# A change to a kernel

A Trainium2 kernel in raw Bass. Each change is traced through the code before it is run; then its result is given, and at the end why.

## The inputs

From the reference program:

~~~python
kernel_name = 'mk_adaln_d1_jaxref_r8_92ca05'
_drawn_inputs = setup_inputs
def setup_inputs(seed: int=0):
    np.random.seed(seed)
    _w = jnp.asarray
    def _L0_attn_setup():
        import jax, jax.numpy as jnp
        import numpy as np
        D_MODEL = 128
        NUM_HEADS = 16
        HEAD_DIM = D_MODEL // NUM_HEADS
        key = jax.random.key(seed)
        ks = jax.random.split(key, 5)
        B, S = (1, 512)
        scale = 0.02
        return {'x': jax.random.normal(ks[0], (B, S, D_MODEL), dtype=jnp.float32), 'w_q': jax.random.normal(ks[1], (D_MODEL, D_MODEL), dtype=jnp.float32) * scale, 'w_k': jax.random.normal(ks[2], (D_MODEL, D_MODEL), dtype=jnp.float32) * scale, 'w_v': jax.random.normal(ks[3], (D_MODEL, D_MODEL), dtype=jnp.float32) * scale, 'w_o': jax.random.normal(ks[4], (D_MODEL, D_MODEL), dtype=jnp.float32) * scale}
    _L0_attn_in = _L0_attn_setup()
    def _L0_ffn_setup():
        import jax, jax.numpy as jnp
        import numpy as np
        SL, BS, HS, FF, E, TOPK = (256, 2, 128, 512, 8, 2)
        key = jax.random.key(seed)
        ks = jax.random.split(key, 6)
        T = SL * BS
        x = jax.random.normal(ks[0], (SL, BS, HS), jnp.float32)
        scores = jax.random.uniform(ks[1], (T, E), jnp.float32)
        expert_weights = jax.random.uniform(ks[2], (T, TOPK), jnp.float32)
        expert_indices = jax.random.randint(ks[3], (T, TOPK), 0, E, jnp.int32)
        w1 = jax.random.normal(ks[4], (E, HS, FF), jnp.float32) * (1.0 / np.sqrt(HS))
        w2 = jax.random.normal(ks[5], (E, FF, HS), jnp.float32) * (1.0 / np.sqrt(FF))
        bias = jnp.zeros((HS,), jnp.float32)
        return dict(x=x, scores=scores, expert_weights=expert_weights, expert_indices=expert_indices, w1=w1, w2=w2, bias=bias)
    _L0_ffn_in = _L0_ffn_setup()
    _L0_c = _w((lambda *s: np.random.randn(*s).astype(np.float32) * 0.05)(2, 128))
    _L0_wmod = _w((lambda *s: np.random.randn(*s).astype(np.float32) * 0.05)(128, 6 * 128) * 128 ** (-0.5))
    _d = {'L0_attn_x': _L0_attn_in['x'], 'L0_attn_w_q': _L0_attn_in['w_q'], 'L0_attn_w_k': _L0_attn_in['w_k'], 'L0_attn_w_v': _L0_attn_in['w_v'], 'L0_attn_w_o': _L0_attn_in['w_o'], 'L0_ffn_scores': _L0_ffn_in['scores'], 'L0_ffn_expert_weights': _L0_ffn_in['expert_weights'], 'L0_ffn_expert_indices': _L0_ffn_in['expert_indices'], 'L0_ffn_w1': _L0_ffn_in['w1'], 'L0_ffn_w2': _L0_ffn_in['w2'], 'L0_ffn_bias': _L0_ffn_in['bias'], 'L0_c': _L0_c, 'L0_wmod': _L0_wmod}
    _x0 = _d['L0_attn_x']
    _d['L0_attn_x'] = jax.random.normal(jax.random.fold_in(jax.random.key(seed), 1), (2, 1024, 128), dtype=_x0.dtype)
    del _x0
    return _d
def setup_inputs(seed=0):
    import zlib
    import numpy as np
    out = dict(_drawn_inputs(seed))
    spreads = {'L0_ffn_bias': (0.0, 0.317)}
    factors = {'L0_attn_w_q': 8.0, 'L0_attn_w_k': 8.0, 'L0_attn_w_v': 8.0, 'L0_attn_w_o': 8.0}
    for name, (base, spread) in spreads.items():
        noise = np.random.default_rng([zlib.crc32(name.encode()), seed]).standard_normal(out[name].shape)
        drawn = base * np.exp(spread * noise) if base else spread * noise
        out[name] = jnp.asarray(drawn.astype(out[name].dtype))
    for name, factor in factors.items():
        out[name] = (out[name] * factor).astype(out[name].dtype)
    return out
~~~

## The kernel

This version passes the check below. Parts that the changes do not touch are left out, as marked.

~~~python
from contextlib import ExitStack
import concourse.bass as bass
from concourse import mybir
F32 = mybir.dt.float32
BF16 = mybir.dt.bfloat16
I32 = mybir.dt.int32
ALU = mybir.AluOpType
ACT = mybir.ActivationFunctionType
AX = mybir.AxisListType
P = 128
EPS = 1e-5
def adaln_block(nc, x, w_q, w_k, w_v, w_o, expert_weights, expert_indices, w1, w2, bias, c, wmod, out):
    B, S, D = x.shape
    H, HD = 16, 8
    assert D == P and H * HD == D
    T = B * S
    NT = T // P
    TB = S // P
    CH = 512
    NCH = T // CH
    CT = CH // P
    E, _, FF = w1.shape
    FT, TOPK = expert_indices.shape
# ... lines 24 to 26 left out
    TERMS = 6
    ROWS = TERMS * HD
    MROWS = 2
    HG = 64
    QH = 4
    G = B * H // QH
    HALVES = S // CH
    U = G * HALVES
    SLOTS = 4
    KT = S // P
    VC = HD + 1
# ... lines 38 to 40 left out
    PRING = 4
    ctx = ExitStack()
    with ctx:
        def sb(name, shape, dt=F32):
            return ctx.enter_context(nc.sbuf_tensor(name, shape, dt))
        def sem(name):
            return ctx.enter_context(nc.semaphore(name))
        q_rows = nc.dram_tensor("q_rows", [B * H, ROWS, S], BF16).ap()
        k_rows = nc.dram_tensor("k_rows", [B * H, ROWS, S], BF16).ap()
        gate_rows = nc.dram_tensor("gate_rows", [E, FT], F32).ap()
        x_sb = sb("x_sb", [P, NT, D])
        xn = sb("xn", [P, NT, D])
        h_t = sb("h_t", [P, T])
        w_nat = sb("w_nat", [P, 4, D])
        w_t = sb("w_t", [P, 3, D])
        wo_g = sb("wo_g", [P, B, D])
        wo_t = sb("wo_t", [P, B, D])
        wmod_sb = sb("wmod_sb", [P, 6 * D])
        c_sb = sb("c_sb", [B, D])
        c_t = sb("c_t", [P, 5, B])
        mod = sb("mod", [P, 6, B])
# ... lines 62 to 64 left out
        gbb = sb("gbb", [P, B])
        gbb_w = sb("gbb_w", [P, B, P])
        gbb_tok = sb("gbb_tok", [P, B, D])
        ident = sb("ident", [P, P])
        ident_b = sb("ident_b", [P, P], BF16)
        ones = sb("ones", [P, P])
        bn = sb("bn", [P, NT, 6])
        mv = sb("mv", [P, NT, 2])
        ve = sb("ve", [P, NT])
# ... lines 74 to 85 stand in the diff
        mrow_sb = [sb(f"mrow_sb{n}", [2 * MROWS, CH], BF16) for n in range(2)]
        probs = sb("probs", [P, PRING, QH, CH])
        o_sb = sb("o_sb", [P, CH])
        o_rec = sb("o_rec", [P, CT, QH])
        heads = sb("heads", [P, B, HALVES, CT, D])
        heads_t = sb("heads_t", [P, NCH, CH])
# ... lines 92 to 94 left out
        hit = sb("hit", [P, E, CT, TOPK])
        gate = sb("gate", [P, CT, E])
        gate_t = sb("gate_t", [E, FT])
        gate_b = sb("gate_b", [P, E, FT])
        h2_t = sb("h2_t", [P, FT])
        w1_sb = [sb(f"w1_sb{n}", [P, FF]) for n in range(2)]
        w2_sb = [sb(f"w2_sb{n}", [P, FB, D]) for n in range(2)]
# ... lines 102 to 119 stand in the diff
                 "w1_in0", "w1_in1", "w2_in0", "w2_in1", "ff1_mm", "gelu_done", "gated", "ff2_mm", "y_sb", "y_turned",
                 "y_added", "stored"]
# ... lines 122 to 127 stand in the diff
        x_rows = x.rearrange("b (t p) d -> p (b t) d", p=P)
# ... lines 129 to 134 stand in the diff
            unit = i * SLOTS + n // KT
            if n < 0 or (type(unit) is int and unit >= U):
                return None
            return unit, n // KT % SLOTS, n % KT
        def start_of(i, q, lead):
            found = stream(i, q, lead)
            return found if found is not None and found[2] == 0 else None
        def pipeline(eng, step):
            for q in range(-LEAD_ROW, 0):
                step(0, q)
            with eng.Fori(0, U // SLOTS - 1) as i:
                for q in range(STEPS):
# ... lines 147 to 157 stand in the diff
                eng.dma_start(k_buf[buf][HG * par:HG * par + ROWS, par::2, :], src).then_inc(k_in[buf], 16)
        def stage_values(eng, buf, g):
            eng.dma_start(v_st[:, buf, :, :, :], v_all[:, g, :, :, :]).then_inc(v_in[buf], 16)
        def send_max_rows(eng, v_next, buf, pair):
            eng.wait_ge(s["m_copied"], 2 * v_next - 1 + pair)
            for par in range(2):
                eng.dma_start(q_buf[buf][HG * par + ROWS:HG * par + ROWS + MROWS, pair, :],
                              mrow_sb[pair][MROWS * par:MROWS * par + MROWS, :]).then_inc(
                                  s["m_rows_b" if pair else "m_rows_a"], 16)
        @block.sync
        def _(sp):
            for n in range(NCH):
                sp.dma_start(x_sb[:, n * CT:(n + 1) * CT, :], x_rows[:, n * CT:(n + 1) * CT, :]).then_inc(x_in[n], 16)
                if n == 0:
                    sp.dma_start(wmod_sb[:, :], wmod).then_inc(s["wmod_in"], 16)
            ew_v = expert_weights.rearrange("(t p) k -> p t k", p=P)
# ... lines 174 to 210 stand in the diff
                    send_max_rows(sp, u + 1, t, 0)
# ... lines 212 to 217 stand in the diff
                    g = i * 2 + (q + LEAD_LOAD) // KT // 2
                    sp.wait_ge(s["col_mm"], (u - 3) * XB)
                    load_q(sp, t, g, t % 2)
# ... lines 221 to 224 left out
                if load and load[1] % 2 == 0 and not (type(load[0]) is int and load[0] < SLOTS):
                    u, t, _ = load
# ... lines 227 to 234 left out
            for n in range(1, NCH):
                sp.wait_ge(s["x1_made"], (n + 1) * CT)
                sp.dma_start(out_rows[:, n * CT:(n + 1) * CT, :], res[:, n * CT:(n + 1) * CT, :]).then_inc(s["stored"], 16)
            with sp.Fori(0, E // 2 - 1) as i:
# ... lines 239 to 242 left out
                    sp.dma_start(w2_sb[n][:, :, :], w2_v[:, i * 2 + n + 2, :, :]).then_inc(s[f"w2_in{n}"], 16)
            sp.wait_ge(s["y_added"], CT)
            sp.dma_start(out_rows[:, 0:CT, :], res[:, 0:CT, :]).then_inc(s["stored"], 16)
# ... lines 246 to 271 stand in the diff
                                   ALU.add).then_inc(s["max_split"], 1)
                pool.wait_ge(s["max_split"], 4 * v_next - 3 + 2 * pair)
                pool.tensor_tensor(mparts[:, pair, :, :, 1], negmax[:, pair, :, :], mparts[:, pair, :, :, 0],
                                   ALU.subtract).then_inc(s["max_split"], 1)
            def step(i, q):
                if start_of(i, q, LEAD_MA):
# ... lines 278 to 284 stand in the diff
            ac.dma_start(c_sb[:, :], c).then_inc(s["c_in"], 16)
            for n, w in enumerate((w_q, w_k, w_v, w_o)):
                ac.dma_start(w_nat[:, n, :], w).then_inc(s["wts_in"], 16)
            ac.dma_start(bias_sb[:, :], bias.rearrange("(p o) -> p o", o=1)).then_inc(s["small_in"], 16)
# ... lines 289 to 321 stand in the diff
            def copy_acc(u_next):
                ac.wait_ge(s["value_mm"], PRING + KT * u_next)
                ac.activation(o_sb[:, :], acc, ACT.Copy).then_inc(s["acc_copied"], 1)
            misc_b = misc.bitcast(BF16)[:, 0:CH]
            def step(i, q):
                now = stream(i, q, LEAD_COL)
                for j in range(QH):
                    if now:
                        u, _, kt = now
                        if j == 0:
                            ac.wait_ge(s["value_mm"], KT * u + kt + 1)
                        ac.wait_ge(s["col_mm"], XB * u + kt * QH + j + 1)
                        ac.activation(probs[:, kt % PRING, j, :], col_scores[j % 2], ACT.Exp,
                                      scale=SCALE).then_inc(s["exp_done"], 1)
                    if j == 0 and start_of(i, q, LEAD_ACC):
                        copy_acc(stream(i, q, LEAD_ACC)[0] + 1)
                if start_of(i, q, LEAD_MA):
# ... lines 339 to 344 stand in the diff
                ac.activation(heads_t[:, n, :], ps[:, 4 + n % 2, :], ACT.Copy).then_inc(s["hd_sb"], 1)
            ac.wait_ge(s["var2"], 1)
            ac.activation(sd[:, 0:CT], ve[:, 0:CT], ACT.Sqrt).then_inc(s["sd2"], 1)
            ac.wait_ge(s["xn2_turned"], 1)
            ac.activation(h2_t[:, :], ps[:, 6, :], ACT.Identity, bias=mod[:, 3, 0:1], scale=mod[:, 4, 0:1]).then_inc(s["h2_made"], 1)
            def gelus(i):
                for n in range(2 * FB):
# ... lines 352 to 354 left out
                    ac.activation(act[:, n % 2, :], ps[:, n % 2, :], ACT.Gelu).then_inc(s["gelu_done"], 1)
            with ac.Fori(0, E // 2) as i:
                gelus(i)
            ac.wait_ge(s["ff2_mm"], E * FB)
            ac.activation(y_t[:, :], ps[:, 2, :], ACT.Identity, bias=gbb[:, 0:1], scale=mod[:, 5, 0:1]).then_inc(s["y_sb"], 1)
# ... lines 360 to 369 stand in the diff
                v.wait_ge(chain_sem, count + 1)
                v.tensor_tensor(rs[:, 1, a:b], rs[:, 0, a:b], rs[:, 0, a:b], ALU.mult).then_inc(chain_sem, 1)
                v.wait_ge(chain_sem, count + 2)
                v.tensor_tensor(rs[:, 2, a:b], rs[:, 1, a:b], ve[:, a:b], ALU.mult).then_inc(chain_sem, 1)
                v.wait_ge(chain_sem, count + 3)
                v.tensor_scalar(rs[:, 1, a:b], rs[:, 2, a:b], -0.5, 1.5, ALU.mult, ALU.add).then_inc(chain_sem, 1)
# ... lines 376 to 412 stand in the diff
            v.wait_ge(s["gates_made"], 2)
            v.tensor_scalar(mag[:, :, :], mag[:, :, :], 0.25, None, ALU.max).then_inc(s["gates_made"], 1)
            v.wait_ge(s["gates_made"], 3)
            v.scalar_tensor_tensor(out=mod[:, 2:6:3, :], in0=sgn[:, :, :], scalar=-1.0, in1=mag[:, :, :],
                                   op0=ALU.add, op1=ALU.mult).then_inc(s["gates_made"], 1)
            v.wait_ge(s["gates_made"], 4)
            v.wait_ge(s["wts_in"], 64)
            for b in range(B):
                v.tensor_scalar(wo_g[:, b, :], w_nat[:, 3, :], mod[:, 2, b:b + 1], None, ALU.mult).then_inc(s["wo_made"], 1)
# ... lines 422 to 436 stand in the diff
                v.scalar_tensor_tensor(out=hit[:, e, :, :], in0=idx_f[:, :, :], scalar=float(e), in1=ew[:, :, :],
# ... lines 438 to 449 stand in the diff
                v.tensor_reduce(negmax[:, j // 2, t, j % 2:j % 2 + 1], row_scores[m % 2].rearrange("p a k -> p (a k)"),
                                AX.X, ALU.max, negate=True).then_inc(s["max_done"], 1)
            def normalise(u_next, b, quad, half):
                o = misc.rearrange("p (t j w) -> p t j w", t=CT, j=QH)
                v.wait_ge(s["o_turned"], u_next)
                v.reciprocal(o_rec[:, :, :], o[:, :, :, HD]).then_inc(s["o_rec_made"], 1)
                v.wait_ge(s["o_rec_made"], u_next)
                v.tensor_tensor(heads[:, b, half, :, bass.ds(quad * QH * HD, QH * HD)].rearrange("p t (j d) -> p t j d", j=QH), o[:, :, :, 0:HD],
                                o_rec[:, :, :].rearrange("p t (j o) -> p t j o", o=1).to_broadcast([P, CT, QH, HD]),
                                ALU.mult).then_inc(s["o_made"], 1)
            def step(i, q):
                now = stream(i, q, LEAD_ROW)
# ... lines 462 to 467 stand in the diff
            pipeline(v, step)
            for n in range(NCH):
                v.wait_ge(s["proj_mm"], n + 1)
                if n == 1:
                    v.wait_ge(s["x_biased"], NT - CT)
                for t in range(CT):
                    v.tensor_tensor(res[:, n * CT + t, :], ps[:, n % 2, t * P:(t + 1) * P], x_sb[:, n * CT + t, :],
                                    ALU.add).then_inc(s["x1_made"], 1)
# ... lines 476 to 490 left out
            def gates(i):
# ... lines 492 to 495 left out
            with v.Fori(0, E // 2) as i:
                gates(i)
            v.wait_ge(s["y_turned"], 1)
            for t in range(CT):
                v.tensor_tensor(res[:, t, :], ps[:, 3, t * P:(t + 1) * P], res[:, t, :], ALU.add).then_inc(s["y_added"], 1)
        @block.tensor
        def _(pe):
            pe.wait_ge(s["ident_made"], 2)
            pe.wait_ge(s["wts_in"], 64)
            pe.wait_ge(s["c_in"], 16)
# ... lines 506 to 512 stand in the diff
            mm.then_inc(s["mod_mm"], 1)
            pe.wait_ge(s["w_turned_sb"], 1)
# ... lines 515 to 560 stand in the diff
                for a in range(S // 512):
                    mm = pe.matmul(row_scores[m % 2][:, a, :], q_buf[buf][:, j // 2, t * P:(t + 1) * P],
                                   k_buf[buf // 2][:, j, a * 512:(a + 1) * 512], start=True, stop=True)
                mm.then_inc(s["row_mm"], 1)
            def col_tile(i, q, j):
                u, buf, kt = stream(i, q, LEAD_COL)
                if kt == 0 and j == 0:
                    pe.wait_ge(s["m_rows_a"], 32 * (u + 1))
                if kt == 0 and j == 2:
                    pe.wait_ge(s["m_rows_b"], 32 * (u + 1))
                pe.wait_ge(s["exp_done"], XB * u + kt * QH + j + 1)
                pe.matmul(col_scores[j % 2], k_buf[buf // 2][:, j, kt * P:(kt + 1) * P], q_buf[buf][:, j // 2, :],
                          start=True, stop=True).then_inc(s["col_mm"], 1)
            def turn_max(v_next, pair):
                pe.wait_ge(s["max_split"], 4 * v_next - 2 + 2 * pair)
                for t in range(CT):
                    mm = pe.transpose(misc_b[0:2 * MROWS, t * P:(t + 1) * P],
                                      mparts[:, pair, t, :, :].rearrange("p j w -> p (j w)"), ident_b[:, :])
                mm.then_inc(s["m_turned"], 1)
            def turn_out(u_next):
                pe.wait_ge(s["acc_copied"], u_next)
                for t in range(CT):
                    mm = pe.transpose(misc[:, t * P:(t + 1) * P], o_sb[:, t * P:(t + 1) * P], ident[:, :])
                mm.then_inc(s["o_turned"], 1)
            def value_tile(i, q):
                u, t, kt = stream(i, q, LEAD_VALUE)
                pe.wait_ge(s["exp_done"], 2 + XB * u + QH * (kt + 1))
                if kt == 0:
                    if t % 2 == 0:
                        pe.wait_ge(v_in[t // 2], 16 * (i + (q + LEAD_VALUE) // STEPS + 1))
                    if type(u) is not int or u > 0:
                        pe.wait_ge(s["acc_copied"], u)
                for j in range(QH):
                    mm = pe.matmul(acc[32 * j:32 * j + VC, :], v_st[:, t // 2, kt, j, :], probs[:, kt % PRING, j, :],
                                   start=(kt == 0), stop=(kt == KT - 1))
                mm.then_inc(s["value_mm"], 1)
            def step(i, q):
# ... lines 598 to 611 stand in the diff
                    pe.wait_ge(s["m_copied"], 2 * u + 5 if type(u) is not int else min(2 * u + 5, 2 * U))
                    if type(u) is int and u > U - 2:
# ... lines 614 to 617 left out
                if start_of(i, q, LEAD_MA):
                    u = stream(i, q, LEAD_MA)[0]
                    if type(u) is not int or u > 0:
                        pe.wait_ge(s["m_copied"], 2 * u)
                    turn_max(u + 1, 0)
                if start_of(i, q, LEAD_MB):
                    u = stream(i, q, LEAD_MB)[0]
                    pe.wait_ge(s["m_copied"], 2 * u + 1)
# ... lines 626 to 631 stand in the diff
                if n >= 2:
                    pe.wait_ge(s["hd_sb"], n - 1)
                for t in range(CT):
                    mm = pe.transpose(ps[:, 4 + n % 2, t * P:(t + 1) * P], heads[:, b, half, t, :],
                                      ident[:, :])
                mm.then_inc(s["hd_turned"], 1)
            pe.wait_ge(s["o_made"], U)
            turn_heads(0)
            for n in range(NCH):
# ... lines 641 to 645 left out
                for t in range(CT):
                    mm = pe.matmul(ps[:, n % 2, t * P:(t + 1) * P], heads_t[:, n, t * P:(t + 1) * P], wo_t[:, n // HALVES, :],
                                   start=True, stop=True)
                mm.then_inc(s["proj_mm"], 1)
            for t in range(CT):
                pe.wait_ge(s["xn2"], t + 1)
                mm = pe.transpose(ps[:, 6, t * P:(t + 1) * P], xn[:, t, :], ident[:, :])
# ... lines 653 to 680 left out
            for t in range(CT):
                mm = pe.transpose(ps[:, 3, t * P:(t + 1) * P], y_t[:, t * P:(t + 1) * P], ident[:, :])
# ... lines 683 to 685 left out
LEAD_COL = LEAD_VALUE + 2
LEAD_MB = LEAD_COL + 3
LEAD_MA = LEAD_MB + 4
LEAD_ROW = LEAD_MB + 8
# ... lines 690 to 708 left out
~~~

## The check

Each version is built for the chip and then run in the instruction-level simulator with its race detector on. The run must end, and the outputs must be finite and agree with the reference within bounds. A version can fail by a data race, a semaphore race, a deadlock, NaN or inf, wrong values, a read of memory that it has not written, or a refusal by the build. The simulator fills memory that was never written with NaN and refuses most reads of bytes that still belong to an earlier tile.

## Change 1, to the kernel above

~~~diff
--- before.py
+++ after.py
@@ -74,12 +74,13 @@
         sd = sb("sd", [P, NT])
         rs = sb("rs", [P, 4, NT])
         split = sb("split", [P, NCH, 2, PARTS, CH], BF16)
-        resid = sb("resid", [P, 2, CH])
+        resid = sb("resid", [P, 4, CH])
         v_all = sb("v_all", [P, G, KT, QH, VC])
         v_st = sb("v_st", [P, 2, KT, QH, VC])
         q_buf = [sb(f"q_buf{n}", [P, 2, CH], BF16) for n in range(SLOTS)]
         k_buf = [sb(f"k_buf{n}", [P, QH, S], BF16) for n in range(2)]
         negmax = sb("negmax", [P, 2, CT, 2])
+        one_rows = sb("one_rows", [MROWS, 2, S], BF16)
         zero_rows = sb("zero_rows", [MROWS, 2, CH], BF16)
         zeros = sb("zeros", [P, CT, 2])
         mparts = sb("mparts", [P, 2, CT, 2, MROWS], BF16)
@@ -102,18 +103,18 @@
         act = sb("act", [P, 2, FT])
         acg = sb("acg", [P, 2, FT])
         y_t = sb("y_t", [P, FT])
-        res = sb("res", [P, NT, D])
+        res = x_sb
         ps = ctx.enter_context(nc.psum_tensor("ps", [P, 8, 512], F32))
         row_scores = [ps[:, 0:2, :], ps[:, 2:4, :]]
         col_scores = [ps[:, 4, :], ps[:, 5, :]]
         acc = ps[:, 6, :]
         misc = ps[:, 7, :]
-        names = ["c_in", "wts_in", "wmod_in", "small_in", "ident_made", "fills_made", "k_filled",
-                 "w_turned", "w_turned_sb", "silu", "mod_mm", "mod_made", "gates_made", "wo_made", "wo_turned",
+        names = ["c_in", "wts_in", "wmod_in", "small_in", "ident_made", "fills_made", "k_filled", "q_cleared", "v_ones", "ones_made", "ident_cleared", "part_low2",
+                 "w_turned", "w_turned_sb", "silu", "silu_dve", "mod_mm", "mod_made", "gates_made", "wo_made", "wo_turned",
                  "wo_turned_sb", "stats", "var_ready", "sd_ready", "rstd", "xn_made", "xn_turned", "h_made",
                  "qk_mm", "v_mm", "part_high", "resid_made", "part_mid", "part_low", "v_made", "q_spilled",
                  "k_spilled", "v_staged", "gate_made", "gate_turned", "gate_t_sb", "gate_spilled", "gate_b_in",
-                 "gbb_made", "gbb_mm", "gbb_tok_made", "x_biased",
+                 "gbb_made", "gates_turned", "gbb_tok_made", "x_biased",
                  "row_mm", "max_done", "max_split", "m_turned", "m_copied", "m_rows_a", "m_rows_b",
                  "col_mm", "exp_done", "value_mm", "acc_copied", "o_turned", "o_rec_made", "o_made",
                  "hd_turned", "hd_sb", "proj_mm", "x1_made", "st2", "var2", "sd2", "rstd2", "xn2", "xn2_turned", "h2_made",
@@ -122,6 +123,7 @@
         s = {n: sem(n) for n in names}
         x_in = [sem(f"x_in{n}") for n in range(NCH)]
         q_in = [sem(f"q_in{n}") for n in range(SLOTS)]
+        spilled = [sem(f"spilled{n}") for n in range(8)]
         v_in = [sem(f"v_in{n}") for n in range(2)]
         k_in = [sem(f"k_in{n}") for n in range(2)]
         block = ctx.enter_context(nc.Block())
@@ -129,6 +131,12 @@
         out_rows = out.rearrange("b (t p) d -> p (b t) d", p=P)
         q_write = q_rows.rearrange("(b h) (d t) n -> b (h d) t n", b=B, t=TERMS)
         k_write = k_rows.rearrange("(b h) (d t) n -> b (h d) t n", b=B, t=TERMS)
+        PROJ = [(0, 1, 4), (1, 1, 5), (0, 0, 0), (1, 0, 6), (2, 1, 5), (3, 1, 4), (2, 0, 5), (3, 0, 4)]
+        NP0 = 4
+        V_BANK = [7, 4, 6, 6]
+        T_BANK = [2, 3, 6, 6]
+        PIECES = {-21: ("turn", 3), -20: ("proj", 5), -19: ("proj", 6), -18: ("proj", 7), -17: ("value", 2),
+                  -16: ("value", 3), -15: ("gates", 0), -13: ("clear", 0)}
         STEPS = SLOTS * KT
         def stream(i, q, lead):
             n = q + lead
@@ -147,11 +155,23 @@
                     step(i, q)
             for q in range(STEPS):
                 step(U // SLOTS - 1, q)
-        def load_q(eng, buf, g, half):
+        def spill(eng, n):
+            chunk, is_k, _ = PROJ[n]
+            b, at = chunk // HALVES, (chunk % HALVES) * CH
+            t = 0
+            for part, k in enumerate((3, 2, 1)):
+                if is_k:
+                    src = split[:, chunk, 1, part:part + 1, :].to_broadcast([P, k, CH])
+                else:
+                    src = split[:, chunk, 0, 0:k, :]
+                eng.dma_start((k_write if is_k else q_write)[b][:, t:t + k, at:at + CH], src).then_inc(spilled[n], 16)
+                t += k
+        def load_q(eng, buf, g, half, first=False):
             for par in range(2):
                 src = q_rows.rearrange("(g r two) w n -> g two w r n", r=2, two=2)[g, par][:, :, half * CH:(half + 1) * CH]
                 eng.dma_start(q_buf[buf][HG * par:HG * par + ROWS, :, :], src).then_inc(q_in[buf], 16)
-                eng.dma_start(q_buf[buf][HG * par + ROWS:HG * par + ROWS + MROWS, :, :], zero_rows[:, :, :]).then_inc(q_in[buf], 16)
+                if not first:
+                    eng.dma_start(q_buf[buf][HG * par + ROWS:HG * par + ROWS + MROWS, :, :], zero_rows[:, :, :]).then_inc(q_in[buf], 16)
         def load_k(eng, buf, g):
             for par in range(2):
                 src = k_rows.rearrange("(g r two) w n -> g two w r n", r=2, two=2)[g, par]
@@ -174,37 +194,29 @@
             ei_v = expert_indices.rearrange("(t p) k -> p t k", p=P)
             sp.dma_start(ew[:, :, :], ew_v).then_inc(s["small_in"], 16)
             sp.dma_start(idx_i[:, :, :], ei_v).then_inc(s["small_in"], 16)
-            for n in range(NCH):
-                b, at = n // HALVES, (n % HALVES) * CH
-                sp.wait_ge(s["part_high"], 2 * n + 2)
-                sp.wait_ge(s["part_mid"], 2 * n + 2)
-                sp.wait_ge(s["part_low"], 2 * n + 2)
-                t = 0
-                for k in (3, 2, 1):
-                    sp.dma_start(q_write[b][:, t:t + k, at:at + CH], split[:, n, 0, 0:k, :]).then_inc(s["q_spilled"], 16)
-                    t += k
-                t = 0
-                for part, k in enumerate((3, 2, 1)):
-                    sp.dma_start(k_write[b][:, t:t + k, at:at + CH],
-                                 split[:, n, 1, part:part + 1, :].to_broadcast([P, k, CH])).then_inc(s["k_spilled"], 16)
-                    t += k
-            sp.wait_ge(s["q_spilled"], 48 * NCH)
-            sp.wait_ge(s["k_spilled"], 48 * NCH)
-            sp.wait_ge(s["fills_made"], 5 + SLOTS)
-            sp.wait_ge(s["k_filled"], 8)
+            sp.wait_ge(s["fills_made"], 3)
+            for n in range(2):
+                for par in range(2):
+                    sp.dma_start(k_buf[n][HG * par + ROWS:HG * par + ROWS + MROWS, par::2, :], one_rows[:, :, :]).then_inc(s["k_filled"], 16)
+            for n in range(3):
+                sp.wait_ge(s["part_low"], n + 1)
+                spill(sp, n)
+            sp.wait_ge(spilled[0], 48)
+            sp.wait_ge(spilled[1], 48)
             load_k(sp, 0, 0)
-            load_q(sp, 0, 0, 0)
-            load_q(sp, 1, 0, 1)
+            sp.wait_ge(spilled[2], 48)
+            sp.wait_ge(s["q_cleared"], SLOTS + 1)
+            load_q(sp, 0, 0, 0, first=True)
+            sp.wait_ge(s["part_low"], 4)
+            spill(sp, 3)
             load_k(sp, 1, 1)
-            load_q(sp, 2, 1, 0)
-            load_q(sp, 3, 1, 1)
-            sp.wait_ge(s["v_made"], NT)
+            load_q(sp, 2, 1, 0, first=True)
+            sp.wait_ge(spilled[3], 48)
+            load_q(sp, 1, 0, 1, first=True)
+            load_q(sp, 3, 1, 1, first=True)
+            sp.wait_ge(s["v_made"], NT // 2)
             stage_values(sp, 0, 0)
             stage_values(sp, 1, 1)
-            sp.wait_ge(s["gate_t_sb"], 1)
-            sp.dma_start(gate_rows[:, :], gate_t[:, :]).then_inc(s["gate_spilled"], 16)
-            sp.wait_ge(s["gate_spilled"], 16)
-            sp.dma_start(gate_b[:, :, :], gate_rows.rearrange("(o e) t -> o e t", o=1).to_broadcast([P, E, FT])).then_inc(s["gate_b_in"], 16)
             def step(i, q):
                 if start_of(i, q, LEAD_MA):
                     u, t, _ = stream(i, q, LEAD_MA)
@@ -212,6 +224,17 @@
                 if start_of(i, q, LEAD_MB):
                     u, t, _ = stream(i, q, LEAD_MB)
                     send_max_rows(sp, u + 1, t, 1)
+                if type(i) is int and q == -12:
+                    for n in range(4, 8):
+                        sp.wait_ge(s["part_low2"], n - 3)
+                        spill(sp, n)
+                    sp.wait_ge(s["gate_t_sb"], 1)
+                    sp.dma_start(gate_rows[:, :], gate_t[:, :]).then_inc(s["gate_spilled"], 16)
+                if q == -1:
+                    for n in range(4, 8):
+                        sp.wait_ge(spilled[n], 48)
+                    sp.wait_ge(s["gate_spilled"], 16)
+                    sp.dma_start(gate_b[:, :, :], gate_rows.rearrange("(o e) t -> o e t", o=1).to_broadcast([P, E, FT])).then_inc(s["gate_b_in"], 16)
                 load = start_of(i, q, LEAD_LOAD)
                 if load and not (type(load[0]) is int and load[0] < SLOTS):
                     u, t, _ = load
@@ -246,26 +269,28 @@
             sp.wait_ge(s["stored"], 16 * NCH)
         @block.gpsimd
         def _(pool):
-            pool.memset(ident[:, :], 0.0).then_inc(s["fills_made"], 1)
-            pool.wait_ge(s["fills_made"], 1)
+            pool.memset(ident[:, :], 0.0).then_inc(s["ident_cleared"], 1)
+            pool.wait_ge(s["ident_cleared"], 1)
             pool.affine_select(out=ident[:, :], in_=ident[:, :], compare_op=ALU.not_equal, fill=1.0, base=0,
                                pattern=[[-1, P]], channel_multiplier=1).then_inc(s["ident_made"], 1)
             pool.wait_ge(s["ident_made"], 1)
             pool.tensor_copy(ident_b[:, :], ident[:, :]).then_inc(s["ident_made"], 1)
-            pool.memset(ones[:, :], 1.0).then_inc(s["fills_made"], 1)
-            pool.memset(v_all[:, :, :, :, :], 1.0).then_inc(s["fills_made"], 1)
-            pool.memset(zero_rows[:, :, :], 0.0).then_inc(s["fills_made"], 1)
+            for n in range(2):
+                pool.memset(k_buf[n][:, :, :].bitcast(F32), 0.0).then_inc(s["fills_made"], 1)
+            pool.memset(one_rows[:, :, :], 1.0).then_inc(s["fills_made"], 1)
             for n in range(SLOTS):
-                pool.memset(q_buf[n][:, :, :], 0.0).then_inc(s["fills_made"], 1)
-            pool.memset(zeros[:, :, :], 0.0).then_inc(s["fills_made"], 1)
-            for n in range(2 * NCH):
+                pool.memset(q_buf[n][:, :, :].bitcast(F32), 0.0).then_inc(s["q_cleared"], 1)
+            pool.memset(v_all[:, :, :, :, HD:VC], 1.0).then_inc(s["v_ones"], 1)
+            pool.memset(zero_rows[:, :, :], 0.0).then_inc(s["q_cleared"], 1)
+            pool.memset(ones[:, :], 1.0).then_inc(s["ones_made"], 1)
+            pool.memset(zeros[:, :, :], 0.0).then_inc(s["ones_made"], 1)
+            pool.wait_ge(s["ones_made"], 2)
+            def low2(n):
+                chunk, is_k, _ = PROJ[n]
                 pool.wait_ge(s["part_mid"], n + 1)
-                pool.tensor_tensor(split[:, n // 2, n % 2, 2, :], resid[:, n % 2, :], split[:, n // 2, n % 2, 1, :],
-                                   ALU.subtract).then_inc(s["part_low"], 1)
-            pool.wait_ge(s["gbb_tok_made"], 1)
-            pool.wait_ge(s["xn_made"], NT)
-            for n in range(CT, NT):
-                pool.tensor_tensor(x_sb[:, n, :], x_sb[:, n, :], gbb_tok[:, n // TB, :], ALU.add).then_inc(s["x_biased"], 1)
+                pool.tensor_tensor(split[:, chunk, is_k, 2, :], resid[:, n % 4, :], split[:, chunk, is_k, 1, :],
+                                   ALU.subtract).then_inc(s["part_low2"], 1)
+            low2(NP0)
             def split_max(v_next, pair):
                 pool.wait_ge(s["max_done"], 2 + MT * (v_next - 1) + (pair + 1) * MT // 2)
                 pool.tensor_tensor(mparts[:, pair, :, :, 0], negmax[:, pair, :, :], zeros[:, :, :],
@@ -278,7 +303,14 @@
                     split_max(stream(i, q, LEAD_MA)[0] + 1, 0)
                 if start_of(i, q, LEAD_MB):
                     split_max(stream(i, q, LEAD_MB)[0] + 1, 1)
-            pool.wait_ge(s["fills_made"], 5 + SLOTS)
+                piece, n = PIECES.get(q, (None, 0))
+                if piece == "proj":
+                    low2(n)
+                if q == -10:
+                    pool.wait_ge(s["gbb_tok_made"], 1)
+                    pool.wait_ge(s["xn_made"], NT)
+                    for n in range(CT, NT):
+                        pool.tensor_tensor(x_sb[:, n, :], x_sb[:, n, :], gbb_tok[:, n // TB, :], ALU.add).then_inc(s["x_biased"], 1)
             pipeline(pool, step)
         @block.scalar
         def _(ac):
@@ -289,33 +321,39 @@
             ac.wait_ge(s["w_turned"], 1)
             ac.activation(c_t[:, 0, :], ps[:, 0, 384:384 + B], ACT.Exp, scale=-1.0).then_inc(s["silu"], 1)
             ac.activation(w_t[:, :, :], ps[:, 0, 0:384].rearrange("p (n d) -> p n d", n=3), ACT.Copy).then_inc(s["w_turned_sb"], 1)
-            for b in range(B):
+            def deviation(b):
                 ac.wait_ge(s["var_ready"], b + 1)
                 ac.activation(sd[:, b * TB:(b + 1) * TB], ve[:, b * TB:(b + 1) * TB], ACT.Sqrt).then_inc(s["sd_ready"], 1)
-            ac.wait_ge(s["mod_made"], 2)
-            for n in range(NCH):
+            def modulate(n):
                 b = n // HALVES
                 ac.wait_ge(s["xn_turned"], n + 1)
-                ac.activation(h_t[:, n * CH:(n + 1) * CH], ps[:, 2 + n % 2, :], ACT.Identity,
+                ac.activation(h_t[:, n * CH:(n + 1) * CH], ps[:, T_BANK[n], :], ACT.Identity,
                               bias=mod[:, 0, b:b + 1], scale=mod[:, 1, b:b + 1]).then_inc(s["h_made"], 1)
-                for w in range(2):
-                    ac.wait_ge(s["qk_mm"], 2 * n + w + 1)
-                    ac.activation(split[:, n, w, 0, :], ps[:, 4 + w, :], ACT.Copy).then_inc(s["part_high"], 1)
-                ac.wait_ge(s["fills_made"], 3)
+            def high_mid(n):
+                chunk, is_k, bank = PROJ[n]
+                ac.wait_ge(s["qk_mm"], n + 1)
+                ac.activation(split[:, chunk, is_k, 0, :], ps[:, bank, :], ACT.Copy).then_inc(s["part_high"], 1)
+                ac.wait_ge(s["resid_made"], n + 1)
+                ac.activation(split[:, chunk, is_k, 1, :], resid[:, n % 4, :], ACT.Copy).then_inc(s["part_mid"], 1)
+            def values(n):
+                ac.wait_ge(s["v_ones"], 1)
                 ac.wait_ge(s["v_mm"], n + 1)
                 for t in range(CT):
                     tile = n * CT + t
                     ac.activation(v_all[:, (tile // TB) * (G // B):(tile // TB + 1) * (G // B), tile % TB, :, 0:HD],
-                                  ps[:, 6, t * P:(t + 1) * P].rearrange("p (q j d) -> p q j d", q=G // B, j=QH),
+                                  ps[:, V_BANK[n], t * P:(t + 1) * P].rearrange("p (q j d) -> p q j d", q=G // B, j=QH),
                                   ACT.Copy).then_inc(s["v_made"], 1)
-                for w in range(2):
-                    ac.wait_ge(s["resid_made"], 2 * n + w + 1)
-                    ac.activation(split[:, n, w, 1, :], resid[:, w, :], ACT.Copy).then_inc(s["part_mid"], 1)
-            ac.wait_ge(s["gbb_made"], B + 1)
-            ac.wait_ge(s["gbb_mm"], B)
-            ac.activation(gbb_tok[:, :, :], ps[:, 1, 0:B * D].rearrange("p (b d) -> p b d", b=B), ACT.Copy).then_inc(s["gbb_tok_made"], 1)
-            ac.wait_ge(s["wo_turned"], 1)
-            ac.activation(wo_t[:, :, :], ps[:, 7, 0:B * D].rearrange("p (b d) -> p b d", b=B), ACT.Copy).then_inc(s["exp_done"], 2)
+            deviation(0)
+            ac.wait_ge(s["mod_made"], 2)
+            modulate(0)
+            modulate(1)
+            deviation(1)
+            for n in range(NP0):
+                high_mid(n)
+            values(0)
+            values(1)
+            modulate(2)
+            high_mid(NP0)
             def copy_max(pair, v_next):
                 ac.wait_ge(s["m_turned"], 2 * v_next - 1 + pair)
                 ac.activation(mrow_sb[pair][:, :], misc_b[0:2 * MROWS, :], ACT.Copy).then_inc(s["m_copied"], 1)
@@ -339,6 +377,18 @@
                     copy_max(0, stream(i, q, LEAD_MA)[0] + 1)
                 if start_of(i, q, LEAD_MB):
                     copy_max(1, stream(i, q, LEAD_MB)[0] + 1)
+                piece, n = PIECES.get(q, (None, 0))
+                if piece == "turn":
+                    modulate(n)
+                if piece == "proj":
+                    high_mid(n)
+                if piece == "value":
+                    values(n)
+                if piece == "gates":
+                    ac.wait_ge(s["gates_turned"], 1)
+                    ac.activation(gbb_tok[:, :, :], ps[:, 6, 0:B * D].rearrange("p (b d) -> p b d", b=B), ACT.Copy).then_inc(s["gbb_tok_made"], 1)
+                    ac.activation(wo_t[:, :, :], ps[:, 6, B * D:2 * B * D].rearrange("p (b d) -> p b d", b=B), ACT.Copy).then_inc(s["wo_turned_sb"], 1)
+                    ac.activation(o_rec[:, 0, 1:2], ident[:, 0:1], ACT.Copy).then_inc(s["exp_done"], 2)
             pipeline(ac, step)
             for n in range(NCH):
                 ac.wait_ge(s["hd_turned"], n + 1)
@@ -360,10 +410,6 @@
         @block.vector
         def _(ve_):
             v = ve_
-            for n in range(2):
-                for par in range(2):
-                    v.memset(k_buf[n][HG * par:HG * (par + 1), par::2, :], 1.0).then_inc(s["k_filled"], 1)
-                    v.memset(k_buf[n][HG * (1 - par):HG * (2 - par), par::2, :], 0.0).then_inc(s["k_filled"], 1)
             def rstd_chain(a, b, ready_sem, ready, count, chain_sem):
                 v.wait_ge(ready_sem, ready)
                 v.reciprocal(rs[:, 0, a:b], sd[:, a:b]).then_inc(chain_sem, 1)
@@ -376,37 +422,54 @@
                 v.wait_ge(chain_sem, count + 4)
                 v.tensor_tensor(rs[:, 3, a:b], rs[:, 0, a:b], rs[:, 1, a:b], ALU.mult).then_inc(chain_sem, 1)
                 v.wait_ge(chain_sem, count + 5)
-            v.wait_ge(s["silu"], 1)
-            v.tensor_scalar(c_t[:, 1, :], c_t[:, 0, :], 1.0, None, ALU.add).then_inc(s["silu"], 1)
-            v.wait_ge(s["silu"], 2)
-            v.reciprocal(c_t[:, 2, :], c_t[:, 1, :]).then_inc(s["silu"], 1)
-            v.wait_ge(s["silu"], 3)
-            v.wait_ge(s["w_turned_sb"], 1)
-            v.tensor_tensor(c_t[:, 3, :], ps[:, 0, 384:384 + B], c_t[:, 2, :], ALU.mult).then_inc(s["silu"], 1)
-            v.wait_ge(s["mod_mm"], 1)
-            v.tensor_copy(mod[:, :, :], ps[:, 1, 0:6 * B].rearrange("p (n b) -> p n b", n=6)).then_inc(s["mod_made"], 1)
-            v.wait_ge(s["mod_made"], 1)
-            v.tensor_scalar(mod[:, 1:5:3, :], mod[:, 1:5:3, :], 1.0, None, ALU.add).then_inc(s["mod_made"], 1)
-            done = 0
-            for b in range(B):
+            def statistics(b):
                 for t in range(TB):
                     n = b * TB + t
                     if t % CT == 0:
                         v.wait_ge(x_in[n // CT], 16)
                     v.bn_stats(bn[:, n, :], x_sb[:, n, :]).then_inc(s["stats"], 1)
-                    done += 1
                 for t in range(TB):
                     n = b * TB + t
-                    v.wait_ge(s["stats"], done - TB + t + 1)
+                    v.wait_ge(s["stats"], 2 * TB * b + t + 1)
                     v.bn_aggr(mv[:, n, :], bn[:, n, :]).then_inc(s["stats"], 1)
-                done += TB
-                v.wait_ge(s["stats"], done)
+                v.wait_ge(s["stats"], 2 * TB * (b + 1))
                 v.tensor_scalar(ve[:, b * TB:(b + 1) * TB], mv[:, b * TB:(b + 1) * TB, 1], EPS, None, ALU.add).then_inc(s["var_ready"], 1)
+            def normalised(b):
                 rstd_chain(b * TB, (b + 1) * TB, s["sd_ready"], b + 1, 5 * b, s["rstd"])
                 for t in range(TB):
                     n = b * TB + t
                     v.tensor_scalar(xn[:, n, :], x_sb[:, n, :], mv[:, n, 0:1], rs[:, 3, n:n + 1],
                                     ALU.subtract, ALU.mult).then_inc(s["xn_made"], 1)
+            def residual(n):
+                chunk, is_k, bank = PROJ[n]
+                v.wait_ge(s["part_high"], n + 1)
+                if n > NP0:
+                    v.wait_ge(s["part_low2"], n - NP0)
+                v.tensor_tensor(resid[:, n % 4, :], ps[:, bank, :], split[:, chunk, is_k, 0, :],
+                                ALU.subtract).then_inc(s["resid_made"], 1)
+            statistics(0)
+            v.wait_ge(s["silu"], 1)
+            v.tensor_scalar(c_t[:, 1, :], c_t[:, 0, :], 1.0, None, ALU.add).then_inc(s["silu_dve"], 1)
+            v.wait_ge(s["silu_dve"], 1)
+            v.reciprocal(c_t[:, 2, :], c_t[:, 1, :]).then_inc(s["silu_dve"], 1)
+            v.wait_ge(s["silu_dve"], 2)
+            v.wait_ge(s["w_turned_sb"], 1)
+            v.tensor_tensor(c_t[:, 3, :], ps[:, 0, 384:384 + B], c_t[:, 2, :], ALU.mult).then_inc(s["silu_dve"], 1)
+            normalised(0)
+            v.wait_ge(s["mod_mm"], 1)
+            v.tensor_copy(mod[:, :, :], ps[:, 1, 0:6 * B].rearrange("p (n b) -> p n b", n=6)).then_inc(s["mod_made"], 1)
+            v.wait_ge(s["mod_made"], 1)
+            v.tensor_scalar(mod[:, 1:5:3, :], mod[:, 1:5:3, :], 1.0, None, ALU.add).then_inc(s["mod_made"], 1)
+            statistics(1)
+            for n in range(NP0):
+                chunk, is_k, _ = PROJ[n]
+                residual(n)
+                v.wait_ge(s["part_mid"], n + 1)
+                v.tensor_tensor(split[:, chunk, is_k, 2, :], resid[:, n % 4, :], split[:, chunk, is_k, 1, :],
+                                ALU.subtract).then_inc(s["part_low"], 1)
+                if n == 2:
+                    normalised(1)
+            v.memset(o_rec[:, 0, 0:1], 0.0).then_inc(s["max_done"], 2)
             v.tensor_scalar(sgn[:, :, :], mod[:, 2:6:3, :], 0.0, 2.0, ALU.is_ge, ALU.mult).then_inc(s["gates_made"], 1)
             v.scalar_tensor_tensor(out=mag[:, :, :], in0=mod[:, 2:6:3, :], scalar=-1.0, in1=mod[:, 2:6:3, :],
                                    op0=ALU.mult, op1=ALU.max).then_inc(s["gates_made"], 1)
@@ -422,15 +485,9 @@
             v.wait_ge(s["small_in"], 48)
             v.tensor_scalar(gbb[:, :], mod[:, 5, :], bias_sb[:, 0:1], None, ALU.mult).then_inc(s["gbb_made"], 1)
             v.wait_ge(s["gbb_made"], 1)
-            v.wait_ge(s["fills_made"], 2)
+            v.wait_ge(s["ones_made"], 1)
             for b in range(B):
                 v.tensor_scalar(gbb_w[:, b, :], ones[:, :], gbb[:, b:b + 1], None, ALU.mult).then_inc(s["gbb_made"], 1)
-            for n in range(2 * NCH):
-                v.wait_ge(s["part_high"], n + 1)
-                if n >= 2:
-                    v.wait_ge(s["part_low"], n - 1)
-                v.tensor_tensor(resid[:, n % 2, :], ps[:, 4 + n % 2, :], split[:, n // 2, n % 2, 0, :],
-                                ALU.subtract).then_inc(s["resid_made"], 1)
             v.tensor_copy(idx_f[:, :, :], idx_i[:, :, :]).then_inc(s["gate_made"], 1)
             v.wait_ge(s["gate_made"], 1)
             for e in range(E):
@@ -438,12 +495,7 @@
                                        op0=ALU.is_equal, op1=ALU.mult).then_inc(s["gate_made"], 1)
             v.wait_ge(s["gate_made"], 1 + E)
             v.tensor_reduce(gate[:, :, :].rearrange("p t e -> p e t"), hit[:, :, :, :], AX.X, ALU.add).then_inc(s["gate_made"], 1)
-            v.wait_ge(s["gate_turned"], 1)
-            v.tensor_copy(gate_t[:, :], ps[0:E, 0, :]).then_inc(s["gate_t_sb"], 1)
-            v.wait_ge(s["v_made"], NT)
-            v.memset(acc, 0.0).then_inc(s["value_mm"], PRING)
-            v.wait_ge(s["gate_t_sb"], 1)
-            v.tensor_copy(o_rec[:, 0, 0:1], ones[:, 0:1]).then_inc(s["max_done"], 2)
+            residual(NP0)
             def row_max(v_next, m):
                 v.wait_ge(s["row_mm"], MT * (v_next - 1) + m + 1)
                 j, t = m // CT, m % CT
@@ -462,6 +514,15 @@
                 if now:
                     for m in range(2 * now[2], 2 * now[2] + 2):
                         row_max(now[0] + 1, m)
+                piece, n = PIECES.get(q - 1, (None, 0))
+                if piece == "proj":
+                    residual(n)
+                if piece == "gates":
+                    v.wait_ge(s["gate_turned"], 1)
+                    v.tensor_copy(gate_t[:, :], ps[0:E, 4, :]).then_inc(s["gate_t_sb"], 1)
+                if piece == "clear":
+                    v.wait_ge(s["wo_turned_sb"], 1)
+                    v.memset(acc, 0.0).then_inc(s["value_mm"], PRING)
                 if start_of(i, q, 0):
                     u, t, _ = stream(i, q, 0)
                     normalise(u + 1, i // 2, i % 2 * 2 + t // 2, t % 2)
@@ -506,7 +567,7 @@
             for n in range(3):
                 pe.transpose(ps[:, 0, n * P:(n + 1) * P], w_nat[:, n, :], ident[:, :])
             pe.transpose(ps[:, 0, 384:384 + B], c_sb[:, :], ident[0:B, 0:B]).then_inc(s["w_turned"], 1)
-            pe.wait_ge(s["silu"], 4)
+            pe.wait_ge(s["silu_dve"], 3)
             pe.wait_ge(s["wmod_in"], 16)
             for n in range(6):
                 mm = pe.matmul(ps[:, 1, n * B:(n + 1) * B], wmod_sb[:, n * D:(n + 1) * D], c_t[:, 3, :], start=True, stop=True)
@@ -515,46 +576,37 @@
             def turn_xn(n):
                 for t in range(CT):
                     pe.wait_ge(s["xn_made"], n * CT + t + 1)
-                    mm = pe.transpose(ps[:, 2 + n % 2, t * P:(t + 1) * P], xn[:, n * CT + t, :], ident[:, :])
+                    mm = pe.transpose(ps[:, T_BANK[n], t * P:(t + 1) * P], xn[:, n * CT + t, :], ident[:, :])
                 mm.then_inc(s["xn_turned"], 1)
-            turn_xn(0)
-            for n in range(NCH):
-                if n + 1 < NCH:
-                    if n >= 1:
-                        pe.wait_ge(s["h_made"], n)
-                    turn_xn(n + 1)
-                pe.wait_ge(s["h_made"], n + 1)
-                for w in range(2):
-                    if n >= 1:
-                        pe.wait_ge(s["resid_made"], 2 * n - 1 + w)
-                    pe.matmul(ps[:, 4 + w, :], w_t[:, w, :], h_t[:, n * CH:(n + 1) * CH], start=True, stop=True).then_inc(s["qk_mm"], 1)
-                if n >= 1:
-                    pe.wait_ge(s["v_made"], n * CT)
+            def project(n):
+                chunk, is_k, bank = PROJ[n]
+                pe.wait_ge(s["h_made"], chunk + 1)
+                pe.matmul(ps[:, bank, :], w_t[:, is_k, :], h_t[:, chunk * CH:(chunk + 1) * CH],
+                          start=True, stop=True).then_inc(s["qk_mm"], 1)
+            def project_v(n):
                 for t in range(CT):
-                    mm = pe.matmul(ps[:, 6, t * P:(t + 1) * P], h_t[:, (n * CT + t) * P:(n * CT + t + 1) * P], w_t[:, 2, :],
+                    mm = pe.matmul(ps[:, V_BANK[n], t * P:(t + 1) * P], h_t[:, (n * CT + t) * P:(n * CT + t + 1) * P], w_t[:, 2, :],
                                    start=True, stop=True)
                 mm.then_inc(s["v_mm"], 1)
-            pe.wait_ge(s["gbb_made"], 1 + B)
-            for b in range(B):
-                pe.matmul(ps[:, 1, b * D:(b + 1) * D], gbb_w[:, b, :], ident[:, :], start=True, stop=True).then_inc(s["gbb_mm"], 1)
-            pe.wait_ge(s["wo_made"], B)
-            for b in range(B):
-                mm = pe.transpose(ps[:, 7, b * D:(b + 1) * D], wo_g[:, b, :], ident[:, :])
-            mm.then_inc(s["wo_turned"], 1)
-            pe.wait_ge(s["gate_made"], 2 + E)
-            for t in range(CT):
-                mm = pe.transpose(ps[0:E, 0, t * P:(t + 1) * P], gate[:, t, :], ident[:, :])
-            mm.then_inc(s["gate_turned"], 1)
-            pe.wait_ge(s["exp_done"], 2)
-            pe.wait_ge(s["h_made"], NCH)
-            pe.wait_ge(s["value_mm"], PRING)
+            turn_xn(0)
+            turn_xn(1)
+            for n in range(NP0):
+                project(n)
+            project_v(0)
+            pe.wait_ge(s["resid_made"], 1)
+            project_v(1)
+            pe.wait_ge(s["resid_made"], 4)
+            turn_xn(2)
+            project(NP0)
             misc_b = misc.bitcast(BF16)[:, 0:CH]
             def row_tile(i, q, m):
                 u, buf, _ = stream(i, q, LEAD_ROW)
                 j, t = m // CT, m % CT
                 if m == 0:
                     loads = i + (q + LEAD_ROW) // STEPS + 1
-                    pe.wait_ge(q_in[buf], 64 * loads)
+                    pe.wait_ge(q_in[buf], 64 * loads - 32)
+                    if q == -LEAD_ROW:
+                        pe.wait_ge(s["k_filled"], 64)
                     if buf % 2 == 0:
                         pe.wait_ge(k_in[buf // 2], 32 * loads)
                 pe.wait_ge(s["max_done"], MT * u + m + 1)
@@ -598,14 +650,14 @@
                 col, row, value = stream(i, q, LEAD_COL), stream(i, q, LEAD_ROW), stream(i, q, LEAD_VALUE)
                 if col:
                     col_tile(i, q, 0)
-                    col_tile(i, q, 1)
                 if row:
                     row_tile(i, q, 2 * row[2])
                 if col:
-                    col_tile(i, q, 2)
+                    col_tile(i, q, 1)
                 if value:
                     value_tile(i, q)
                 if col:
+                    col_tile(i, q, 2)
                     col_tile(i, q, 3)
                 if start_of(i, q, 0):
                     u = stream(i, q, 0)[0]
@@ -626,6 +678,35 @@
                     if type(u) is not int or u > 1:
                         pe.wait_ge(s["o_made"], u - 1)
                     turn_max(u + 1, 1)
+                piece, n = PIECES.get(q, (None, 0))
+                if piece == "turn":
+                    turn_xn(n)
+                if piece == "proj":
+                    if n == 5:
+                        pe.wait_ge(s["v_made"], 2 * CT)
+                    else:
+                        pe.wait_ge(s["resid_made"], n - 1)
+                    project(n)
+                if piece == "value":
+                    pe.wait_ge(s["v_made"], n * CT)
+                    project_v(n)
+                if piece == "gates":
+                    pe.wait_ge(s["gbb_made"], 1 + B)
+                    pe.wait_ge(s["v_made"], NT)
+                    for b in range(B):
+                        pe.matmul(ps[:, 6, b * D:(b + 1) * D], gbb_w[:, b, :], ident[:, :], start=True, stop=True)
+                    pe.wait_ge(s["wo_made"], B)
+                    for b in range(B):
+                        mm = pe.transpose(ps[:, 6, (B + b) * D:(B + b + 1) * D], wo_g[:, b, :], ident[:, :])
+                    mm.then_inc(s["gates_turned"], 1)
+                    pe.wait_ge(s["gate_made"], 2 + E)
+                    pe.wait_ge(s["resid_made"], 8)
+                    for t in range(CT):
+                        mm = pe.transpose(ps[0:E, 4, t * P:(t + 1) * P], gate[:, t, :], ident[:, :])
+                    mm.then_inc(s["gate_turned"], 1)
+                if PIECES.get(q - 1, (None, 0))[0] == "clear":
+                    pe.wait_ge(s["value_mm"], PRING)
+                    pe.wait_ge(s["gate_t_sb"], 1)
             pipeline(pe, step)
             def turn_heads(n):
                 b, half = n // HALVES, n % HALVES
~~~

### Trace

1. Hunks in order.
- Buffers: `resid` grows to 4 slots, `one_rows` is new, and `res` becomes an alias of `x_sb`.
- Semaphores: `q_cleared`, `v_ones`, `ones_made`, `ident_cleared`, `part_low2`, `silu_dve`, `gates_turned` and eight `spilled`.
- Tables: `PROJ`, `V_BANK`, `T_BANK` and `PIECES` assign PSUM banks and prologue steps.
- SP: spills go per projection, first q loads skip the zero rows, and half the spills plus the gate spill move to q = -12 and -1.
- Pool: fills are regrouped, `low2` handles projections 4..7, and the x bias moves to q = -10.
- ACT and DVE: preparation is split into functions, partly run from `PIECES`. The `k_buf` fills leave DVE.
- PE: projections are reordered, pieces run at step ends, and col tiles 1 and 2 move.

2. Space and `res`. `resid` adds 2*512*4 = 4096 B, `one_rows` adds 2*1024*2 = 4096 B, and `res` frees 16*128*4 = 8192 B, so the net is zero. The add into `res` reads and writes the same elements. Pool's bias on tiles 4..15 waits `xn_made` 16, behind every statistics read, and DVE waits `x_biased` 12 before adding. Chunk 0 stays unbiased and takes its bias through `y_t`. Lines 476 to 490 are left out.

3. Are all rows of `k_buf` and `q_buf` written? Pool zeroes both `k_buf` whole, then `one_rows`: `fills_made` 3. SP waits 3 and writes ones to rows 48..49 and 112..113 of the `par::2` heads, four DMAs, `k_filled` 64. PE waits 64 on the first row tile. The old ones in rows 50..63 met zero q rows, so zeros there change nothing. `load_k` writes only 48 rows, so the ones persist. For q, `q_cleared` 5 counts four buffers and `zero_rows`, and SP waits 5 before `load_q`.

4. `q_in` counts. First load: two DMAs, 32. Later loads: four, 64. PE waits 64*loads-32: 32, 96, 160, which match 32, 32+64, 32+128. Each is the full total issued by then.

5. Spills before loads. `PROJ` 0,1 are K of chunks 0,1; 2,3 are Q of chunks 0,1. `load_k(0,0)` follows `spilled[0]` and `[1]` at 48 each (three DMAs). Buffers 0 and 2 (half 0) follow `spilled[2]`; 1 and 3 follow `spilled[3]`. Does spill 3 clash with `load_q(0)`? It writes columns 512..1023, while the load reads 0..511, so no element is shared. Batch 1 starts at group 4. SP waits all of `spilled[4..7]` at q = -1, ahead of any loop load.

6. Values. `stage_values` of groups 0 and 1 needs tiles 0..7: `v_made` 8 is waited. ACT waits `v_ones` before writing columns 0..7, so column 8 is there too. Some staging waits for later groups are left out. SP at q = -12 waits `gate_t_sb`, which follows PE's `v_made` 16, so batch 1 values precede later staging anyway.

7. PSUM banks before the pipeline.
- Bank 0: `project(2)` comes after `w_turned_sb` and `silu_dve` 3, both old readers.
- Bank 4: `project(0)`, then `project_v(1)` behind `resid_made` 1.
- Bank 6: `project(3)`, then `turn_xn(2)` behind `resid_made` 4.
- Bank 5: `project(4)` comes behind the same 4, covering `residual(1)`.
- Bank 7: `project_v(0)` is its first use.

Row tiles take banks 0..3. `max_done` 2 is posted by a memset behind `residual(2)` and the `mod` copy on DVE's FIFO, and PE has waited `h_made` 2 for banks 2 and 3.

8. Banks in the pieces. `turn_xn(3)` on 6: `project(4)` waited `h_made` 3. `project(5)` on 4 waits `v_made` 8, which also frees bank 7 for `turn_max`. `project(6)` on 5 waits `resid_made` 5, that is residual 4. `project(7)` on 4 waits 6, residual 5. `project_v(2)` on 6 comes after `h_made` 4 inside `project(5)`; `project_v(3)` waits `v_made` 12; the gates wait 16. The gate transposes on 4 wait `resid_made` 8, which frees 5 as well. `acc` is cleared after `wo_turned_sb`, and PE waits `value_mm` 4 and `gate_t_sb` at q = -12. No two engines are left unordered on a bank.

9. Do the pieces run at usable steps? `LEAD_VALUE` is left out; `LEAD_ROW` is that plus 13. Piece -21 needs `LEAD_VALUE` of at least 8, which equals KT. With 8, MA falls on -17, MB on -13, col on -10 and value on -8, all consistent with the clear on -12. The printed lines do not prove the number.

10. `resid` reuse. `residual(4)` rewrites slot 0, read by ACT's mid 0 and DVE's low 0. DVE waited `part_mid` 1, and its own earlier read is covered by DVE's later waits on its own increments, `gates_made` 4 and `gate_made` 1 + E, which stand ahead of `residual(4)`. Residuals 5, 6 and 7 reuse slots 1..3 the same way. Pool's low 4 reads slot 0, never rewritten. `part_low2` 1, 2, 3 are extra waits.

11. Deadlock before the pipeline. DVE: statistics 0, silu, normalised 0, mod, statistics 1. ACT: `deviation(0)` needs `var_ready` 1; modulate 0,1 need turns 1,2, fed by eight `xn_made`; `deviation(1)` needs `var_ready` 2. DVE residuals 0..2 interleave with ACT's high and mid, then normalised 1 has `sd_ready` 2. Residual 3 frees PE's `resid_made` 4, giving turn 3, h 3, qk 5, high 5, residual 4, mid 5, Pool low. `stats` waits: base 16*b plus t+1, final 16 and 32, right.

12. Deadlock in the pieces. At -18 PE projects 7, needing residual 5, done by DVE at -19. ACT's mid 7 and Pool's `low2(7)` wait for residual 7, which DVE does at -17 after that step's row maxima. Those need PE's row tiles of -17. Are they ahead of PE's `turn_max`, which waits Pool? The first is printed ahead; the second is in lines 614 to 617, also ahead of MA. `copy_max(0)` on ACT then follows. Gates at -15: `v_made` 16 from ACT at -16, `resid_made` 8 from -17, then DVE copies at -14. SP at -12 waits for nothing later than that.

13. Col order. `col_tile(1)` waits only for all exps of kt-1, which need values up to kt-5. The value tile now sits ahead of col 2 and needs exps of two steps earlier; its `acc_copied` wait needs ACT past exp j=0, fed by col 0. No cycle appears.

14. Small operands. ACT writes `o_rec[:, 0, 1:2]` from `ident`, ordered behind PE's `ident_made` through `w_turned`; DVE's reciprocal comes after `o_turned`. Does `exp_done` 2 still release columns safely? It sits after the `wo_t` copy on ACT's FIFO queue. Each new semaphore has one issuing engine.

15. Weighing. No step left a fault. The riskiest new access is the chain of reuses of bank 6 during the prologue, closed by `pe.wait_ge(s["v_made"], n * CT)` and the `value_mm` wait. The residual doubt is `LEAD_VALUE` and other hidden lines. The forecast is a pass.

Verdict before the run: it passes the check (chance of passing: 83 in 100).

### Result

The version passed the check.

## Why change 1 passed

A near version failed with a data race:

~~~text
RaceCondition: Single-core race (core 0)
READ(c_t) without proper synchronization with prior op WRITE(c_t) which is DVE instruction #23, but this READ is only synchronized with DVE instructions through #21.
Prior Instruction I-1734 : DVE TensorScalarPtr wait:S[silu]>=1 out=[dt.float32@c_t_set+2:[[10, 128], [1, 2]]] in=[dt.float32@c_t_set:[[10, 128], [1, 2]], 1] op0=AluOpType.add reverse0=False op1=AluOpType.bypass reverse1=False apply_transpose=False is_tensor_scalar_addr=False is_scalar_tensor_tensor=False is_tensor_tensor_scan=False negate_second_output=False  update:S[silu]++1
[cut]
~~~

From that version to this one (the hunks that bear on the fault; 2 others are left out):

~~~diff
--- before.py
+++ after.py
@@ -111,5 +111,5 @@
         misc = ps[:, 7, :]
         names = ["c_in", "wts_in", "wmod_in", "small_in", "ident_made", "fills_made", "k_filled", "q_cleared", "v_ones", "ones_made", "ident_cleared", "part_low2",
-                 "w_turned", "w_turned_sb", "silu", "mod_mm", "mod_made", "gates_made", "wo_made", "wo_turned",
+                 "w_turned", "w_turned_sb", "silu", "silu_dve", "mod_mm", "mod_made", "gates_made", "wo_made", "wo_turned",
                  "wo_turned_sb", "stats", "var_ready", "sd_ready", "rstd", "xn_made", "xn_turned", "h_made",
                  "qk_mm", "v_mm", "part_high", "resid_made", "part_mid", "part_low", "v_made", "q_spilled",
@@ -422,15 +423,4 @@
                 v.tensor_tensor(rs[:, 3, a:b], rs[:, 0, a:b], rs[:, 1, a:b], ALU.mult).then_inc(chain_sem, 1)
                 v.wait_ge(chain_sem, count + 5)
-            v.wait_ge(s["silu"], 1)
-            v.tensor_scalar(c_t[:, 1, :], c_t[:, 0, :], 1.0, None, ALU.add).then_inc(s["silu"], 1)
-            v.wait_ge(s["silu"], 2)
-            v.reciprocal(c_t[:, 2, :], c_t[:, 1, :]).then_inc(s["silu"], 1)
-            v.wait_ge(s["silu"], 3)
-            v.wait_ge(s["w_turned_sb"], 1)
-            v.tensor_tensor(c_t[:, 3, :], ps[:, 0, 384:384 + B], c_t[:, 2, :], ALU.mult).then_inc(s["silu"], 1)
-            v.wait_ge(s["mod_mm"], 1)
-            v.tensor_copy(mod[:, :, :], ps[:, 1, 0:6 * B].rearrange("p (n b) -> p n b", n=6)).then_inc(s["mod_made"], 1)
-            v.wait_ge(s["mod_made"], 1)
-            v.tensor_scalar(mod[:, 1:5:3, :], mod[:, 1:5:3, :], 1.0, None, ALU.add).then_inc(s["mod_made"], 1)
             def statistics(b):
                 for t in range(TB):
@@ -460,10 +450,10 @@
             statistics(0)
             v.wait_ge(s["silu"], 1)
-            v.tensor_scalar(c_t[:, 1, :], c_t[:, 0, :], 1.0, None, ALU.add).then_inc(s["silu"], 1)
-            v.wait_ge(s["silu"], 2)
-            v.reciprocal(c_t[:, 2, :], c_t[:, 1, :]).then_inc(s["silu"], 1)
-            v.wait_ge(s["silu"], 3)
+            v.tensor_scalar(c_t[:, 1, :], c_t[:, 0, :], 1.0, None, ALU.add).then_inc(s["silu_dve"], 1)
+            v.wait_ge(s["silu_dve"], 1)
+            v.reciprocal(c_t[:, 2, :], c_t[:, 1, :]).then_inc(s["silu_dve"], 1)
+            v.wait_ge(s["silu_dve"], 2)
             v.wait_ge(s["w_turned_sb"], 1)
-            v.tensor_tensor(c_t[:, 3, :], ps[:, 0, 384:384 + B], c_t[:, 2, :], ALU.mult).then_inc(s["silu"], 1)
+            v.tensor_tensor(c_t[:, 3, :], ps[:, 0, 384:384 + B], c_t[:, 2, :], ALU.mult).then_inc(s["silu_dve"], 1)
             normalised(0)
             v.wait_ge(s["mod_mm"], 1)
@@ -578,5 +568,5 @@
                 pe.transpose(ps[:, 0, n * P:(n + 1) * P], w_nat[:, n, :], ident[:, :])
             pe.transpose(ps[:, 0, 384:384 + B], c_sb[:, :], ident[0:B, 0:B]).then_inc(s["w_turned"], 1)
-            pe.wait_ge(s["silu"], 4)
+            pe.wait_ge(s["silu_dve"], 3)
             pe.wait_ge(s["wmod_in"], 16)
             for n in range(6):
~~~

The place where the near version broke was the `c_t` chain on DVE, where each instruction reads what the one before wrote. The vector engine page says the DRAIN does not make a same-engine read-after-write safe, and the message applies the same rule.

Here the add increments `silu_dve`, the reciprocal is behind `v.wait_ge(s["silu_dve"], 1)`, the product behind `v.wait_ge(s["silu_dve"], 2)`, and PE reads `c_t[:, 3, :]` behind `pe.wait_ge(s["silu_dve"], 3)`. The chain stands once and only DVE increments that semaphore, so each value is reached only by the write it stands for.

In the near version the chain stood twice, all on `silu`. ACT's increment and the first copy's three bring `silu` to 4. The second copy's waits for 2 and 3 are then already met, so they order nothing. The message names a DVE TensorScalarPtr with `wait:S[silu]>=1` writing `c_t_set+2`, instruction #23. By count, five instructions of the first copy and 17 of `statistics(0)` precede the second add, which makes it the 23rd. The unsynchronised read is likely the second reciprocal; the message is cut before naming it.

Removing the duplicate is what cures this: the passing kernel before the change ran one chain safely on `silu`. The separate name keeps ACT's increment out of the count.

The trace in hindsight. Steps 7, 8, 10 and 11 decided the forecast, by recounting bank, `resid` and `stats` waits. The `c_t` chain got only the name `silu_dve` in step 1, PE's wait for `silu_dve` 3 in step 7 (for bank 0), the word "silu" in step 11 and "one issuing engine" in step 14; DVE's own waits 1 and 2 were not quoted, so the place where the near version broke was closed thinly.

Step 9 leaned on the unseen `LEAD_VALUE`. Step 12 placed the second row tile in left-out lines as if known. Step 13 leaned on the unseen `LEAD_ACC`, and step 5 on `LEAD_LOAD`. The pass settles these doubts for the simulator: no cycle was met. It settles nothing about the chip.

To carry over. When a change moves a chain of dependent DVE instructions, check that the old copy is gone and that each semaphore wait can be met only by the write it guards, since a second copy on the same counter finds its waits already satisfied.
